# PSUM ring order and issue order of the first-norm spread, the first hidden products and the half-batch normalisations in a pipelined four-layer step

A Trainium2 kernel in raw Bass, reviewed for correctness before it was run.

## The reference

~~~python
import numpy as np
import jax
import jax.numpy as jnp
def _softmax(x, axis=-1):
    return jax.nn.softmax(x, axis=axis)
def _gelu(x):
    return jax.nn.gelu(x, approximate=True)
def _silu(x):
    return jax.nn.silu(x)
def _sigmoid(x):
    return jax.nn.sigmoid(x)
def _layernorm(x, axis=-1, eps=1e-05):
    m = jnp.mean(x, axis=axis, keepdims=True)
    v = jnp.var(x, axis=axis, keepdims=True)
    return (x - m) / jnp.sqrt(v + eps)
def _scatter_add(tgt, idx, src, axis=0):
    return tgt.at[idx].add(src)
def _segment_sum(src, seg, n):
    return jax.ops.segment_sum(src, seg, n)
kernel_name = 'mk_seq_postln_d1_jaxref_r8_62df2b'
def setup_inputs(seed: int=0):
    np.random.seed(seed)
    _w = jnp.asarray
    def _L0_attn_setup():
        import jax, jax.numpy as jnp
        import numpy as np
        NUM_BLOCKS = 4
        B, S, D = (4, 512, 128)
        A, FF = (128, 512)
        LN_EPS = 1e-06
        def _ln(x, s, b):
            m = jnp.mean(x, axis=-1, keepdims=True)
            v = jnp.mean(jnp.square(x - m), axis=-1, keepdims=True)
            return (x - m) * jax.lax.rsqrt(v + LN_EPS) * s + b
        key = jax.random.key(seed)
        ks = jax.random.split(key, 8)
        w = lambda k, shape: jax.random.normal(k, shape, dtype=jnp.float32) * 0.02
        return {'x': jax.random.normal(ks[0], (B, S, D), dtype=jnp.float32), 'Wq': w(ks[1], (NUM_BLOCKS, D, A)), 'bq': jnp.zeros((NUM_BLOCKS, A), jnp.float32), 'Wk': w(ks[2], (NUM_BLOCKS, D, A)), 'bk': jnp.zeros((NUM_BLOCKS, A), jnp.float32), 'Wv': w(ks[3], (NUM_BLOCKS, D, A)), 'bv': jnp.zeros((NUM_BLOCKS, A), jnp.float32), 'Wo': w(ks[4], (NUM_BLOCKS, A, D)), 'bo': jnp.zeros((NUM_BLOCKS, D), jnp.float32), 'ln1_s': jnp.ones((NUM_BLOCKS, D), jnp.float32), 'ln1_b': jnp.zeros((NUM_BLOCKS, D), jnp.float32), 'W1': w(ks[5], (NUM_BLOCKS, D, FF)), 'b1': jnp.zeros((NUM_BLOCKS, FF), jnp.float32), 'W2': w(ks[6], (NUM_BLOCKS, FF, D)), 'b2': jnp.zeros((NUM_BLOCKS, D), jnp.float32), 'ln2_s': jnp.ones((NUM_BLOCKS, D), jnp.float32), 'ln2_b': jnp.zeros((NUM_BLOCKS, D), jnp.float32)}
    _L0_attn_in = _L0_attn_setup()
    def _L0_ffn_setup():
        import jax, jax.numpy as jnp
        import numpy as np
        EPS = 1e-06
        LN_EPS = 1e-05
        def _absmean_core(W):
            gamma = jnp.mean(jnp.abs(W)) + EPS
            Ws = W / gamma
            Wq = jnp.sign(Ws) * jnp.minimum(jnp.round(jnp.abs(Ws)), 1.0)
            return (Wq, gamma)
        @jax.custom_vjp
        def absmean(W):
            return _absmean_core(W)[0]
        def _absmean_fwd(W):
            Wq, gamma = _absmean_core(W)
            return (Wq, gamma)
        def _absmean_bwd(gamma, g):
            return (g / gamma,)
        absmean.defvjp(_absmean_fwd, _absmean_bwd)
        def layernorm(x, w, b, eps=LN_EPS):
            mu = jnp.mean(x, axis=-1, keepdims=True)
            var = jnp.mean((x - mu) ** 2, axis=-1, keepdims=True)
            return (x - mu) * jax.lax.rsqrt(var + eps) * w + b
        key = jax.random.key(seed)
        k1, k2, k3 = jax.random.split(key, 3)
        d, h = (128, 512)
        B, T = (8, 256)
        return {'x': jax.random.normal(k1, (B, T, d), jnp.float32), 'W_fc': jax.random.normal(k2, (h, d), jnp.float32), 'ln_w': jnp.ones((h,), jnp.float32), 'ln_b': jnp.zeros((h,), jnp.float32), 'W_proj': jax.random.normal(k3, (d, h), jnp.float32)}
    _L0_ffn_in = _L0_ffn_setup()
    _d = {'L0_attn_x': _L0_attn_in['x'], 'L0_attn_Wq': _L0_attn_in['Wq'], 'L0_attn_bq': _L0_attn_in['bq'], 'L0_attn_Wk': _L0_attn_in['Wk'], 'L0_attn_bk': _L0_attn_in['bk'], 'L0_attn_Wv': _L0_attn_in['Wv'], 'L0_attn_bv': _L0_attn_in['bv'], 'L0_attn_Wo': _L0_attn_in['Wo'], 'L0_attn_bo': _L0_attn_in['bo'], 'L0_attn_ln1_s': _L0_attn_in['ln1_s'], 'L0_attn_ln1_b': _L0_attn_in['ln1_b'], 'L0_attn_W1': _L0_attn_in['W1'], 'L0_attn_b1': _L0_attn_in['b1'], 'L0_attn_W2': _L0_attn_in['W2'], 'L0_attn_b2': _L0_attn_in['b2'], 'L0_attn_ln2_s': _L0_attn_in['ln2_s'], 'L0_attn_ln2_b': _L0_attn_in['ln2_b'], 'L0_ffn_W_fc': _L0_ffn_in['W_fc'], 'L0_ffn_ln_w': _L0_ffn_in['ln_w'], 'L0_ffn_ln_b': _L0_ffn_in['ln_b'], 'L0_ffn_W_proj': _L0_ffn_in['W_proj']}
    _x0 = _d['L0_attn_x']
    _d['L0_attn_x'] = jax.random.normal(jax.random.fold_in(jax.random.key(seed), 1), (2, 2048, 128), dtype=_x0.dtype)
    del _x0
    return _d
def reference(L0_attn_x, L0_attn_Wq, L0_attn_bq, L0_attn_Wk, L0_attn_bk, L0_attn_Wv, L0_attn_bv, L0_attn_Wo, L0_attn_bo, L0_attn_ln1_s, L0_attn_ln1_b, L0_attn_W1, L0_attn_b1, L0_attn_W2, L0_attn_b2, L0_attn_ln2_s, L0_attn_ln2_b, L0_ffn_W_fc, L0_ffn_ln_w, L0_ffn_ln_b, L0_ffn_W_proj):
    def _L0_attn_ref(x, Wq, bq, Wk, bk, Wv, bv, Wo, bo, ln1_s, ln1_b, W1, b1, W2, b2, ln2_s, ln2_b):
        import jax, jax.numpy as jnp
        import numpy as np
        NUM_BLOCKS = 4
        B, S, D = (4, 512, 128)
        A, FF = (128, 512)
        LN_EPS = 1e-06
        def _ln(x, s, b):
            m = jnp.mean(x, axis=-1, keepdims=True)
            v = jnp.mean(jnp.square(x - m), axis=-1, keepdims=True)
            return (x - m) * jax.lax.rsqrt(v + LN_EPS) * s + b
        for i in range(NUM_BLOCKS):
            residual = x
            q = x @ Wq[i] + bq[i]
            k = x @ Wk[i] + bk[i]
            v = x @ Wv[i] + bv[i]
            Q = jax.nn.elu(q) + 1.0
            K = jax.nn.elu(k) + 1.0
            KV = jnp.einsum('nsh,nsh->nh', K, v, precision='highest')
            Ksum = jnp.sum(K, axis=1)
            Z = 1.0 / (Q * Ksum[:, None, :] + 1e-06)
            V = Q * KV[:, None, :] * Z
            a = jax.nn.gelu(V @ Wo[i] + bo[i])
            a = jax.nn.gelu(a)
            x = _ln(a + residual, ln1_s[i], ln1_b[i])
            residual = x
            h = jax.nn.gelu(x @ W1[i] + b1[i])
            f = jax.nn.gelu(h @ W2[i] + b2[i])
            x = _ln(f + residual, ln2_s[i], ln2_b[i])
        return x
    def _L0_ffn_ref(x, W_fc, ln_w, ln_b, W_proj):
        import jax, jax.numpy as jnp
        import numpy as np
        EPS = 1e-06
        LN_EPS = 1e-05
        def _absmean_core(W):
            gamma = jnp.mean(jnp.abs(W)) + EPS
            Ws = W / gamma
            Wq = jnp.sign(Ws) * jnp.minimum(jnp.round(jnp.abs(Ws)), 1.0)
            return (Wq, gamma)
        @jax.custom_vjp
        def absmean(W):
            return _absmean_core(W)[0]
        def _absmean_fwd(W):
            Wq, gamma = _absmean_core(W)
            return (Wq, gamma)
        def _absmean_bwd(gamma, g):
            return (g / gamma,)
        absmean.defvjp(_absmean_fwd, _absmean_bwd)
        def layernorm(x, w, b, eps=LN_EPS):
            mu = jnp.mean(x, axis=-1, keepdims=True)
            var = jnp.mean((x - mu) ** 2, axis=-1, keepdims=True)
            return (x - mu) * jax.lax.rsqrt(var + eps) * w + b
        h = jnp.einsum('btd,hd->bth', x, absmean(W_fc))
        h = jax.nn.gelu(h, approximate=False)
        h = layernorm(h, ln_w, ln_b)
        return jnp.einsum('bth,dh->btd', h, absmean(W_proj))
    x = L0_attn_x
    x = _layernorm(x + _L0_attn_ref(x, L0_attn_Wq, L0_attn_bq, L0_attn_Wk, L0_attn_bk, L0_attn_Wv, L0_attn_bv, L0_attn_Wo, L0_attn_bo, L0_attn_ln1_s, L0_attn_ln1_b, L0_attn_W1, L0_attn_b1, L0_attn_W2, L0_attn_b2, L0_attn_ln2_s, L0_attn_ln2_b), axis=-1)
    x = _layernorm(x + _L0_ffn_ref(x, L0_ffn_W_fc, L0_ffn_ln_w, L0_ffn_ln_b, L0_ffn_W_proj), axis=-1)
    return x
_drawn_inputs = setup_inputs
def setup_inputs(seed=0):
    import zlib
    import numpy as np
    out = dict(_drawn_inputs(seed))
    spreads = {'L0_attn_bq': (0.0, 2.0),
     'L0_attn_bk': (0.0, 0.8),
     'L0_attn_bv': (0.0, 0.8),
     'L0_attn_bo': (0.0, 0.1),
     'L0_attn_ln1_s': (1.0, 0.2),
     'L0_attn_ln1_b': (0.0, 0.1),
     'L0_attn_b1': (0.0, 0.523),
     'L0_attn_b2': (0.0, 0.1),
     'L0_attn_ln2_s': (1.0, 0.2),
     'L0_attn_ln2_b': (0.0, 0.1),
     'L0_ffn_ln_w': (1.0, 0.2),
     'L0_ffn_ln_b': (0.0, 0.1)}
    factors = {'L0_attn_Wq': 64.0, 'L0_attn_Wk': 8.0, 'L0_attn_Wv': 8.0, 'L0_attn_Wo': 8.0}
    for name, (base, spread) in spreads.items():
        noise = np.random.default_rng([zlib.crc32(name.encode()), seed]).standard_normal(out[name].shape)
        drawn = base * np.exp(spread * noise) if base else spread * noise
        out[name] = jnp.asarray(drawn.astype(out[name].dtype))
    for name, factor in factors.items():
        out[name] = (out[name] * factor).astype(out[name].dtype)
    return out
~~~

## The kernel before

This version passed the check below.

Parts that the change does not touch are left out, as marked.

~~~python
from contextlib import ExitStack
import concourse.bass as bass
from concourse import mybir
P = 128
LAYERS = 4
BATCHES = 2
SEQ = 2048
TOKENS = BATCHES * SEQ
BANK = 512
PAIR = 2 * BANK
PAIRS = TOKENS // PAIR
PAIRS_PER_BATCH = PAIRS // BATCHES
FF = 512
FT = FF // P
ROW = 128
ROWS_PER_PAIR = PAIR // ROW
ROWS = PAIRS_PER_BATCH * ROWS_PER_PAIR
STEPS = LAYERS * BATCHES
LOW = 32
ZEPS = 1e-6
BLOCK_EPS = 1e-6
OUTER_EPS = 1e-5
F32 = mybir.dt.float32
F32R = mybir.dt.float32r
I32 = mybir.dt.int32
ALU = mybir.AluOpType
ACT = mybir.ActivationFunctionType
AX = mybir.AxisListType
WQ, WK, WV, WO, W1, W2 = 0, P, 2 * P, 3 * P, 4 * P, 4 * P + FF
PAR = W2 + FF
BQ, BK, BV, BO, LN1S, LN1B = range(6)
B2, LN2S, LN2B = range(3)
NATT, NOUT = 6, 3
LAYER_COLS = PAR + NATT + NOUT + FT
QKV = 3 * P
RSQRT_STEPS = 9
FOLD_STEPS = 7
RING = 4
ORDER = [("k", 0), ("v", 0), ("q", 0), ("k", 1), ("v", 1), ("q", 1), ("f", 0), ("fold", 0), ("o", 0), ("o", 1),
         ("f", 1), ("c1", 0), ("c2", 0), ("c1", 1), None, ("v1", 0), ("v1", 1), ("r1", 0),
         None, ("r1", 1), ("h", 0, 0), None, ("h", 0, 1), None, ("h", 0, 2), ("h", 0, 3), ("c2", 1), ("r2", 0),
         ("h", 1, 0), ("v2", 1), ("h", 1, 1), ("h", 1, 2), ("h", 1, 3), None, None, ("r2", 1)]
assert len(ORDER) % RING == 0
OF_STEP_BEFORE = ("f", "c2", "v2", "r2")
HIDDEN = [[("h", p, j) for j in range(FT)] for p in range(PAIRS)]
TURNS = [("f2", 2), ("f2+", 2), ("cx", 0), ("cx", 1), ("f2", 3), ("f2+", 3), ("vx", 0), ("c2", 2), ("c2", 3),
         ("rx", 0), ("rx", 1), ("v2", 1)] + HIDDEN[0] + HIDDEN[1]
TURNS += [("r2", 2), ("r2", 3), ("f", 0), ("f+", 0), ("cx", 2), ("cx", 3), ("g", 0), ("vx", 1), ("g", 1), ("f", 1),
          ("rx", 2), ("rx", 3), ("f+", 1), ("rf", 0)] + HIDDEN[2]
TURNS += [("rf", 1)] + HIDDEN[3] + [("cz", 0), ("g", 2), ("f", 2), ("f+", 2), ("rf", 2), ("g", 3), ("f", 3), ("f+", 3)]
TURNS += [("rf", 3), ("cz", 1), ("vz", 0), ("cz", 2), ("cz", 3), ("rz", 0), ("rz", 1), ("vz", 1), ("rz", 2), ("rz", 3)]
LAST = [key for key in TURNS if key[0][-1] != "+"]
def build(nc, x_in, layers_in, fc_in, proj_in, ffn_ln_in, out):
    with ExitStack() as ctx:
        def sb(name, shape, dt=F32):
            return ctx.enter_context(nc.sbuf_tensor(name, shape, dt))
        def sem(name):
            return ctx.enter_context(nc.semaphore(name))
        x = sb("x", [P, TOKENS])
        xh = sb("xh", [P, TOKENS], F32R)
        xl = sb("xl", [P, TOKENS], F32R)
        y = sb("y", [P, TOKENS])
        s = y
        yc = sb("yc", [P, TOKENS])
        h = sb("h", [P, 2, FT * PAIR])
        sq1 = sb("sq1", [P, 2, PAIR])
        sq2 = sb("sq2", [P, 2, PAIR])
        a1 = sb("a1", [P, 2, PAIR])
        a2 = sb("a2", [P, 2, PAIR])
        kw = sb("kw", [P, 2, PAIR])
        qw = sb("qw", [P, 2, PAIR])
        kk = sb("kk", [P, 2, PAIR])
        raw = sb("raw", [P, LAYER_COLS])
        wh = sb("wh", [P, QKV + FF], F32R)
        wl = sb("wl", [P, QKV + FF], F32R)
        w2 = sb("w2", [P, FF])
        wo = sb("wo", [P, P])
        wo_kv = sb("wo_kv", [P, P])
        att = sb("att", [P, NATT])
        outp = sb("outp", [P, NOUT])
        b1 = sb("b1", [P, FT])
        minus_b = sb("minus_b", [P, 2])
        b_plus = sb("b_plus", [P, 2])
        ksum = sb("ksum", [P, PAIRS_PER_BATCH])
        kvsum = sb("kvsum", [P, PAIRS_PER_BATCH])
        fold = sb("fold", [P, FOLD_STEPS])
        bias_o = sb("bias_o", [P, 1])
        vv = sb("vv", [ROWS, ROW])
        tf = sb("tf", [ROWS, ROW])
        ry = sb("ry", [ROWS, ROW])
        mu = sb("mu", [ROWS, ROW])
        rr1 = sb("rr1", [LOW + ROWS, ROW], F32R)
        rr2 = sb("rr2", [LOW + ROWS_PER_PAIR, 2, ROW], F32R)
        rr3 = sb("rr3", [LOW + ROWS, ROW], F32R)
        center = sb("center", [P, P], F32R)
        slide = sb("slide", [P, 2 * ROWS - 1])
        slide_ff = sb("slide_ff", [P, 2 * ROWS - 1])
        ones = sb("ones", [P, P])
        ones_ff = sb("ones_ff", [P, P])
        pick = sb("pick", [LOW + ROWS, ROWS, P], F32R)
        fc = sq2[:, 0, 0:FF]
        proj = sq2[:, 0, FF:2 * FF]
        tern = sq2[:, 1, 0:FF]
        ffn_norm = sb("ffn_norm", [P, 2 * FT])
        tfc = sb("tfc", [P, FF], F32R)
        pw = sb("pw", [P, FF])
        gam = sb("gam", [P, 2, 4])
        cb = sb("cb", [P, 1])
        tile = [ctx.enter_context(nc.psum_tensor(f"tile{n}", [P, PAIR], F32)) for n in range(RING)]
        att_in, w_in, ffn_in, stored = (sem(n) for n in ("att_in", "w_in", "ffn_in", "stored"))
        x_loaded = [sem(f"x_loaded_{p}") for p in range(PAIRS)]
        x_again = [sem(f"x_again_{n}") for n in range(BATCHES)]
        const_ready, zero_ready, g_part = (sem(n) for n in ("const_ready", "zero_ready", "g_part"))
        k_mm, v_mm, q_mm, fold_mm, o_mm, h_mm, f_mm, gam_mm, cb_mm, pw_mm, rf_mm, g_mm = (
            sem(n) for n in ("k_mm", "v_mm", "q_mm", "fold_mm", "o_mm", "h_mm", "f_mm", "gam_mm", "cb_mm", "pw_mm",
                             "rf_mm", "g_mm"))
        k_neg, k_exp, q_exp, s_ln, s_ready, o_once, o_ready, f_ready, h_ready, g_sq, p_out = (
            sem(n) for n in ("k_neg", "k_exp", "q_exp", "s_ln", "s_ready", "o_once", "o_ready", "f_ready", "h_ready",
                             "g_sq", "p_out"))
        att_ready, w_hi, w_lo, w1_hi, w1_lo, w2_ready, b_ready = (
            sem(n) for n in ("att_ready", "w_hi", "w_lo", "w1_hi", "w1_lo", "w2_ready", "b_ready"))
        k_round, k_ready, kv_ready, q_neg, q_round, q_max, folded, bias_ready = (
            sem(n) for n in ("k_round", "k_ready", "kv_ready", "q_neg", "q_round", "q_max", "folded", "bias_ready"))
        tern_step, gam_step, s_sum, moment, y_step = (
            sem(n) for n in ("tern_step", "gam_step", "s_sum", "moment", "y_step"))
        y_ready, y_hi, y_lo, c_mm, yc_ready, sq_ready, var_mm, rsqrt, r_ready, r_mm, x_norm, x_new, x_hi, x_lo = (
            {n: sem(f"{name}_{n}") for n in names} for name, names in (
# ... lines 128 to 142 left out
        def reader(t, key):
# ... lines 144 to 146 left out
            return {
                "k": (k_ready, of_t), "v": (kv_ready, of_t), "q": (q_max, of_t), "o": (o_once, of_t),
                "fold": (bias_ready, t + 1), "h": (h_ready, 2 * FT * t + p * FT + key[-1] + 1),
                "c1": (yc_ready["1"], of_t), "v1": (rsqrt["1"], (of_t - 1) * RSQRT_STEPS + 1),
                "r1": (x_norm["1"], 3 * t + 2 + p), "f": (f_ready, of_b), "c2": (yc_ready["2"], of_b),
                "v2": (rsqrt["2"], (t - 1) * RSQRT_STEPS + 1), "r2": (x_norm["2"], of_b),
            }[kind]
        def last_reader(key):
# ... lines 155 to 226 left out
                for p in range(PAIRS_PER_BATCH):
                    pool.wait_ge(x_new["2"], 2 * (t - 1) + p + 1)
                    pool.tensor_tensor(xl[:, cols(n, p)], x[:, cols(n, p)], xh[:, cols(n, p)].bitcast(F32),
                                       ALU.subtract).then_inc(x_lo["2"], 1)
            with pool.Fori(0, LAYERS - 1) as i:
                low_parts(0, 2 * i + 1)
                low_parts(1, 2 * i + 2)
            low_sums(0, 2 * (STEPS - 2))
            low_sums(1, 2 * (STEPS - 1))
            for p in range(PAIRS):
                pool.wait_ge(h_ready, 2 * FT * STEPS + p * FT + 2)
                if p >= 2:
                    pool.wait_ge(g_mm, 2 * (p - 1))
                pool.tensor_tensor(kw[:, p % 2, :], h[:, p % 2, 0:PAIR], h[:, p % 2, PAIR:2 * PAIR],
                                   ALU.add).then_inc(g_part, 1)
                for j in range(2, FT):
                    pool.wait_ge(h_ready, 2 * FT * STEPS + p * FT + j + 1)
                    pool.wait_ge(g_part, p * (FT - 1) + j - 1)
                    pool.tensor_tensor(kw[:, p % 2, :], kw[:, p % 2, :], h[:, p % 2, j * PAIR:(j + 1) * PAIR],
                                       ALU.add).then_inc(g_part, 1)
        @block.scalar
        def _(act):
            def squares(k, slot, n, p, done, reuse=None):
                act.wait_ge(c_mm[k], done + 1)
                if reuse is not None:
                    act.wait_ge(var_mm[k], reuse)
                act.activation(squares_of[k][:, p, :], tile[slot][:, :], ACT.Square).then_inc(sq_ready[k], 1)
                act.activation(yc[:, cols(n, p)], tile[slot][:, :], ACT.Copy).then_inc(yc_ready[k], 1)
            def step(t, n, layer, attend=True, left=True):
                def exps(p):
                    m = 2 * t + p
                    act.wait_ge(k_mm, m + 1)
                    act.activation(kw[:, p, :], tile[slot_of(("k", p))][:, :], ACT.Relu, bias=minus_b[:, 1:2],
                                   scale=-1.0).then_inc(k_neg, 1)
                    act.wait_ge(k_neg, m + 1)
                    act.activation(kw[:, p, :], kw[:, p, :], ACT.Exp, scale=-1.0).then_inc(k_exp, 1)
                    act.wait_ge(q_mm, m + 1)
                    act.activation(qw[:, p, :], tile[slot_of(("q", p))][:, :], ACT.Relu, bias=minus_b[:, 0:1],
                                   scale=-1.0).then_inc(q_neg, 1)
                    act.wait_ge(q_neg, m + 1)
                    act.activation(qw[:, p, :], qw[:, p, :], ACT.Exp, scale=-1.0).then_inc(q_exp, 1)
                def shares(p):
                    act.wait_ge(folded, t * FOLD_STEPS + 3)
                    act.wait_ge(q_max, 2 * t + p + 1)
                    act.activation(s[:, cols(n, p)], s[:, cols(n, p)], ACT.Ln, bias=1.0,
                                   scale=fold[:, 2:3]).then_inc(s_ln, 1)
                def shares_out(p):
                    act.wait_ge(s_ln, 2 * t + p + 1)
                    act.activation(s[:, cols(n, p)], s[:, cols(n, p)], ACT.Exp, scale=-1.0).then_inc(s_ready, 1)
                if attend:
                    act.preload_act_table_set("natural_log_exp_and_others")
                    act.wait_ge(b_ready, 2 * (layer + 1))
                    exps(0)
                    exps(1)
                    shares(0)
                    shares_out(0)
                    shares(1)
                    shares_out(1)
                def fed(p):
                    act.wait_ge(f_mm, 2 * (t - 1) + p + 1)
                    act.activation(a2[:, p, :], tile[slot_of(("f", p))][:, :], ACT.Gelu_apprx_tanh,
                                   bias=outp[:, B2:B2 + 1]).then_inc(f_ready, 1)
                def up(p, js):
                    for j in js:
                        act.wait_ge(h_mm, 2 * FT * t + p * FT + j + 1)
                        act.activation(h[:, p, j * PAIR:(j + 1) * PAIR], tile[slot_of(("h", p, j))][:, :],
                                       ACT.Gelu_apprx_tanh, bias=b1[:, j:j + 1]).then_inc(h_ready, 1)
                if left:
                    fed(0)
                if attend:
                    act.wait_ge(bias_ready, t + 1)
                    for p in range(2):
                        act.wait_ge(o_mm, 2 * t + p + 1)
                        act.activation(a1[:, p, :], tile[slot_of(("o", p))][:, :], ACT.Gelu_apprx_tanh,
                                       bias=bias_o[:, 0:1]).then_inc(o_once, 1)
                        act.wait_ge(o_once, 2 * t + p + 1)
                        act.activation(a1[:, p, :], a1[:, p, :], ACT.Gelu_apprx_tanh).then_inc(o_ready, 1)
                squares("1", slot_of(("c1", 0)), n, 0, 2 * t)
                if left:
                    squares("2", slot_of(("c2", 0)), 1 - n, 0, 2 * (t - 1))
                squares("1", slot_of(("c1", 1)), n, 1, 2 * t + 1)
                def first_high(p, at, width, turn):
                    c = bank_cols(n, p, at, width)
                    act.wait_ge(x_norm["1"], 3 * t + turn + 1)
                    act.activation(xh[:, c], yc[:, c], ACT.Identity, bias=att[:, LN1B:LN1B + 1]).then_inc(x_hi["1"], 1)
                if left:
                    fed(1)
                if attend:
                    first_high(0, 0, BANK, 0)
                    first_high(0, BANK, BANK, 1)
                    first_high(1, 0, PAIR, 2)
                    up(0, range(FT))
                if left:
                    squares("2", slot_of(("c2", 1)), 1 - n, 1, 2 * (t - 1) + 1)
                if attend:
                    up(1, range(FT))
            step(0, 0, 0, left=False)
            with act.Fori(0, LAYERS - 1) as i:
                step(2 * i + 1, 1, i)
                step(2 * i + 2, 0, i + 1)
            step(STEPS - 1, 1, LAYERS - 1)
            def last_fed(p):
                m = 2 * STEPS - PAIRS + p
                act.wait_ge(f_mm, m + 1)
                act.activation(a2[:, p % 2, :], tile[last_slot_of(("f2", p))][:, :], ACT.Gelu_apprx_tanh,
                               bias=outp[:, B2:B2 + 1]).then_inc(f_ready, 1)
            def last_squares(k, p):
                first = 2 * STEPS - PAIRS if k == "2" else 0
                squares(k, last_slot_of((f"c{k}", p)), p // 2, p % 2, first + p, 1 if k != "2" and p >= 2 else None)
            def last_hidden(p):
                q = p % 2
                for j in range(FT):
                    act.wait_ge(h_mm, 2 * FT * STEPS + p * FT + j + 1)
                    if p >= 2 and j == 0:
                        act.wait_ge(f_mm, 2 * STEPS + p - 1)
                        act.wait_ge(g_part, (p - 1) * (FT - 1))
                    act.activation(h[:, q, j * PAIR:(j + 1) * PAIR], tile[last_slot_of(("h", p, j))][:, :],
                                   ACT.Gelu).then_inc(h_ready, 1)
            def hidden_squares(p):
                q = p % 2
                if p >= 2:
                    act.wait_ge(s_sum, (p - 1) * (FT - 1))
                    act.wait_ge(g_mm, 2 * (p - 1))
                for j, square in enumerate((a1, qw, kk, a2)):
                    act.wait_ge(h_ready, 2 * FT * STEPS + p * FT + j + 1)
                    act.activation(square[:, q, :], h[:, q, j * PAIR:(j + 1) * PAIR], ACT.Square).then_inc(g_sq, 1)
            def projected(p):
                act.wait_ge(f_mm, 2 * STEPS + p + 1)
                act.activation(yc[:, cols(p // 2, p % 2)], tile[last_slot_of(("f", p))][:, :], ACT.Copy).then_inc(p_out, 1)
            last_fed(2)
            last_squares("x", 0)
            last_squares("x", 1)
            last_fed(3)
            last_squares("2", 2)
            last_squares("2", 3)
            last_hidden(0)
            last_hidden(1)
            hidden_squares(0)
            hidden_squares(1)
            projected(0)
            last_squares("x", 2)
            last_squares("x", 3)
            projected(1)
            last_hidden(2)
            hidden_squares(2)
            last_hidden(3)
            hidden_squares(3)
            last_squares("z", 0)
            projected(2)
            projected(3)
            last_squares("z", 1)
            last_squares("z", 2)
            last_squares("z", 3)
        @block.vector
        def _(dve):
            def rsqrt_of(k, call, src, rows, high, low, eps, variance=None):
                base = call * RSQRT_STEPS
                v, f, r = (z[0:rows, :] for z in (vv, tf, ry))
                if variance is None:
                    dve.tensor_scalar(v, src, eps, None, ALU.add).then_inc(rsqrt[k], 1)
                else:
                    variance(rsqrt[k])
                dve.wait_ge(rsqrt[k], base + 1)
                dve.tensor_scalar(r.bitcast(I32), v.bitcast(I32), -0.5, float(0x5F3759DF), ALU.mult,
                                  ALU.add).then_inc(rsqrt[k], 1)
                dve.wait_ge(rsqrt[k], base + 2)
                dve.tensor_tensor(f, r, r, ALU.mult).then_inc(rsqrt[k], 1)
                dve.wait_ge(rsqrt[k], base + 3)
                dve.scalar_tensor_tensor(f, f, -0.5, v, ALU.mult, ALU.mult).then_inc(rsqrt[k], 1)
                dve.wait_ge(rsqrt[k], base + 4)
                dve.scalar_tensor_tensor(r, f, 1.5, r, ALU.add, ALU.mult).then_inc(rsqrt[k], 1)
                dve.wait_ge(rsqrt[k], base + 5)
                dve.tensor_tensor(f, r, r, ALU.mult).then_inc(rsqrt[k], 1)
                dve.wait_ge(rsqrt[k], base + 6)
# ... lines 401 to 452 left out
            def ternary():
                dve.wait_ge(gam_mm, 1)
                sums_of_w = tile[slot_of(("c2", 0))]
                for n, (w, z) in enumerate(((fc, tfc), (proj, pw))):
                    base = 5 * n
# ... lines 458 to 474 left out
            def centered_projection():
                dve.wait_ge(pw_mm, 1)
                for j in range(FT):
                    dve.tensor_tensor(pw[:, j * P:(j + 1) * P], pw[:, j * P:(j + 1) * P], tile[slot_of(("v2", 1))][:, 0:P],
                                      ALU.subtract).then_inc(gam_step, 1)
            def step(t, n, layer, attend=True, left=True, next_layer=None, last=False):
                def keys(p):
                    m = 2 * t + p
# ... lines 483 to 519 left out
                b = 1 - n
                if attend:
                    keys(0)
                    queries(0)
# ... lines 524 to 533 left out
                def second_rsqrt():
                    dve.wait_ge(var_mm["2"], t)
                    rsqrt_of("2", t - 1, tile[slot_of(("v2", 1))][0:ROWS_PER_PAIR, 0:ROW], ROWS_PER_PAIR,
                             rr2[0:ROWS_PER_PAIR, 1, :], rr2[LOW:LOW + ROWS_PER_PAIR, 1, :], BLOCK_EPS)
                def second_norm(p):
                    m = 2 * (t - 1) + p
                    normed("2", cols(b, p), tile[slot_of(("r2", p))][:, :], m + 1, m, outp[:, LN2S:LN2S + 1],
                           outp[:, LN2B:LN2B + 1], None if last else PAIRS + m)
                def first_scaled(p, at, width):
                    c = bank_cols(n, p, at, width)
                    dve.wait_ge(r_mm["1"], 2 * t + p + 1)
                    dve.wait_ge(yc_ready["1"], 2 * t + p + 1)
                    dve.scalar_tensor_tensor(yc[:, c], yc[:, c], att[:, LN1S:LN1S + 1], tile[slot_of(("r1", p))][:, at:at + width],
                                             ALU.mult, ALU.mult).then_inc(x_norm["1"], 1)
                def first_shifted(p, at, width, turn):
# ... lines 549 to 557 left out
                if left:
                    second_sum(0)
                if attend:
                    for p in range(2):
                        dve.wait_ge(o_ready, 2 * t + p + 1)
                        dve.tensor_tensor(y[:, cols(n, p)], a1[:, p, :], x[:, cols(n, p)], ALU.add).then_inc(y_ready["1"], 1)
                if not left:
                    ternary()
                    scaled_projection()
                if attend:
                    for p, rows, rr in ((0, ROWS_PER_PAIR, rr2[:, 0, :]), (1, ROWS, rr1)):
                        dve.wait_ge(var_mm["1"], 2 * t + p + 1)
                        rsqrt_of("1", 2 * t + p, tile[slot_of(("v1", p))][0:rows, 0:ROW], rows, rr[0:rows, :],
                                 rr[LOW:LOW + rows, :], BLOCK_EPS)
                    first_scaled(0, 0, BANK)
                    first_shifted(0, 0, BANK, 0)
                    first_scaled(0, BANK, BANK)
                    first_low(0, 0, BANK, 0)
                    first_shifted(0, BANK, BANK, 1)
                    first_low(0, BANK, BANK, 1)
                    first_scaled(1, 0, PAIR)
                if left:
                    second_sum(1)
                if attend:
                    first_shifted(1, 0, PAIR, 2)
                    first_low(1, 0, PAIR, 2)
                if left:
                    second_norm(0)
                    if attend and n == 1 and next_layer is not None:
                        take_attention(next_layer)
                    second_rsqrt()
                    second_norm(1)
                else:
                    centered_projection()
                if attend and n == 0:
                    if left:
                        dve.wait_ge(x_new["2"], 2 * t)
# ... lines 595 to 622 left out
            def last_second(p):
                m = 2 * STEPS - PAIRS + p
                normed("2", cols(p // 2, p % 2), tile[last_slot_of(("r2", p))][:, :], m + 1, m, outp[:, LN2S:LN2S + 1],
                       outp[:, LN2B:LN2B + 1])
            def outer(p):
# ... lines 628 to 639 left out
            def hidden_rsqrt(p):
# ... lines 641 to 643 left out
                def variance(done):
                    dve.tensor_copy(m, g[:, 0:ROW]).then_inc(moment, 1)
                    dve.tensor_scalar(v, g[:, BANK:BANK + ROW], OUTER_EPS, None, ALU.add).then_inc(moment, 1)
                    dve.wait_ge(moment, 3 * p + 2)
                    dve.tensor_tensor(m, m, m, ALU.mult).then_inc(moment, 1)
# ... lines 649 to 693 left out
        def _(pe):
            def halves(slot):
                return [(tile[slot][:, c * BANK:(c + 1) * BANK], c * BANK) for c in range(PAIR // BANK)]
            def part(n, p, at):
                return slice(n * SEQ + p * PAIR + at, n * SEQ + p * PAIR + at + BANK)
            def centered(k, slot, n, p, ready):
                for dst, at in halves(slot):
# ... lines 701 to 739 left out
            def step(t, n, layer, attend=True, left=True):
                def absent(key):
                    return key is None or not (left if key[0] in OF_STEP_BEFORE else attend)
                def free(key):
                    at = ORDER.index(key) - RING
                    while absent(ORDER[at]) if at >= 0 else ORDER[at] is None:
                        at -= RING
                    earlier = ORDER[at]
                    if at < 0 and earlier[0] == "r2":
                        pe.wait_ge(x_hi["2"], 2 * t + earlier[1] + 1)
                    elif at < 0 and earlier[0] == "v2":
                        pass
                    elif at < 0:
# ... lines 753 to 756 left out
                def product(slots, w0s, p, done, hi, lo):
                    for half in range(PAIR // BANK):
                        for slot, w0 in zip(slots, w0s):
                            dst, at = halves(slot)[half]
# ... lines 761 to 771 left out
                def qkv(p):
                    for name, w0, done in (("k", WK, k_mm), ("v", WV, v_mm), ("q", WQ, q_mm)):
                        product([free((name, p))], [w0], p, done, lambda half: (x_hi["2"], 2 * t + p + 1),
                                lambda half: (x_lo["2"], 2 * t + p + 1))
                def up(p, js):
                    pe.wait_ge(w1_lo, 2 * layer + 2)
                    product([free(("h", p, j)) for j in js], [QKV + j * P for j in js], p, h_mm,
                            lambda half: (x_hi["1"], 3 * t + (half + 1 if p == 0 else 3)),
                            lambda half: (x_lo["1"], 3 * t + (half + 1 if p == 0 else 3)))
                def down(p, half):
                    if half == 0:
                        free(("f", p))
                        pe.wait_ge(h_ready, 2 * FT * (t - 1) + (p + 1) * FT)
                    dst, at = halves(slot_of(("f", p)))[half]
                    for j in range(FT):
                        mm = pe.matmul(dst, w2[:, j * P:(j + 1) * P], h[:, p, j * PAIR + at:j * PAIR + at + BANK],
                                       start=(j == 0), stop=(j == FT - 1))
                    if half == 1:
                        mm.then_inc(f_mm, 1)
                def attention_out():
                    slot = free(("fold", 0))
                    pe.wait_ge(folded, (t + 1) * FOLD_STEPS)
                    pe.matmul(tile[slot][:, 0:1], wo[:, :], fold[:, 5:6], start=True, stop=True).then_inc(fold_mm, 1)
                    for p in range(2):
                        slot = free(("o", p))
                        pe.wait_ge(s_ready, 2 * t + p + 1)
                        for dst, at in halves(slot):
                            mm = pe.matmul(dst, wo_kv[:, :], s[:, part(n, p, at)], start=True, stop=True)
                        mm.then_inc(o_mm, 1)
                def first_variance(p):
                    slot = free(("v1", p))
                    joint = p == 1 and left
                    rows = ROWS if p == 1 else ROWS_PER_PAIR
                    dst = tile[slot][0:rows, 0:ROW]
                    if joint:
                        pe.wait_ge(sq_ready["2"], 2 * (t - 1) + 1)
                        mean_rows(dst, slide, rows, sq2[:, 0, :], ROWS_PER_PAIR, True, False)
                    pe.wait_ge(sq_ready["1"], 2 * t + p + 1)
                    mean_rows(dst, slide, rows, sq1[:, p, :], 0, not joint, True).then_inc(var_mm["1"], 1)
                def second_variance():
                    slot = free(("v2", 1))
                    pe.wait_ge(sq_ready["2"], 2 * (t - 1) + 2)
                    mean_rows(tile[slot][0:ROWS_PER_PAIR, 0:ROW], slide, ROWS_PER_PAIR, sq2[:, 1, :], 0,
                              True, True).then_inc(var_mm["2"], 1)
                def first_rstd(p):
                    slot = free(("r1", p))
                    pe.wait_ge(r_ready["1"], 2 * (2 * t + p + 1))
                    if p == 0:
                        mm = spread(slot, rr2[:, 0, :], ROWS_PER_PAIR, 0)
                    else:
                        mm = spread(slot, rr1[:, :], ROWS, 0)
                    mm.then_inc(r_mm["1"], 1)
                def second_rstd(p):
                    slot = free(("r2", p))
                    if p == 0:
                        pe.wait_ge(r_ready["1"], 4 * (t + 1))
                        mm = spread(slot, rr1[:, :], ROWS, ROWS_PER_PAIR)
                    else:
                        pe.wait_ge(r_ready["2"], 2 * t)
                        mm = spread(slot, rr2[:, 1, :], ROWS_PER_PAIR, 0)
                    mm.then_inc(r_mm["2"], 1)
                def first_centered(p):
                    centered("1", free(("c1", p)), n, p, 2 * t + p + 1)
                def second_centered(p):
                    centered("2", free(("c2", p)), 1 - n, p, 2 * (t - 1) + p + 1)
                if attend:
                    pe.wait_ge(w_lo, layer + 1)
                    qkv(0)
                    qkv(1)
                if left:
                    pe.wait_ge(w2_ready, 2 * (layer if attend and n == 0 else layer + 1) if attend else 2 * LAYERS)
                    down(0, 0)
                    down(0, 1)
                if attend:
                    attention_out()
                if left:
                    down(1, 0)
                else:
                    weight_sums(free(("c2", 0)))
                first_centered(0)
                if left:
                    second_centered(0)
                first_centered(1)
                if not left:
                    projected_ln_b(free(("f", 1)))
                first_variance(0)
                first_variance(1)
                first_rstd(0)
                if left:
                    down(1, 1)
                if attend:
                    first_rstd(1)
                    up(0, [0, 1])
                    up(0, [2])
                    up(0, [3])
                if left:
                    second_centered(1)
                    second_rstd(0)
                if attend:
                    up(1, [0])
                if left:
                    second_variance()
                else:
                    projection_means(free(("v2", 1)))
                if attend:
                    up(1, [1])
                    up(1, [2])
                    up(1, [3])
                if left:
                    second_rstd(1)
            step(0, 0, 0, left=False)
            pe.wait_ge(gam_step, 3 + 2 * FT)
            with pe.Fori(0, LAYERS - 1) as i:
                step(2 * i + 1, 1, i)
                step(2 * i + 2, 0, i + 1)
            step(STEPS - 1, 1, LAYERS - 1)
            def last(key):
                kind, p = key[0], key[1]
                n, q = p // 2, p % 2
                if kind in ("f", "f+", "f2", "f2+"):
                    half = int(kind[-1] == "+")
                    name, weights, ready = ("f2", w2, 2 * FT * (STEPS - 1) + (q + 1) * FT) if kind[:2] == "f2" else (
                        "f", pw, 2 * FT * STEPS + (p + 1) * FT)
                    slot = last_slot_of((name, p))
                    if half == 0:
                        freed(slot, (name, p))
                        pe.wait_ge(h_ready, ready)
                    dst, at = halves(slot)[half]
                    for j in range(FT):
                        mm = pe.matmul(dst, weights[:, j * P:(j + 1) * P], h[:, q, j * PAIR + at:j * PAIR + at + BANK],
                                       start=(j == 0), stop=(j == FT - 1))
                    if half == 1:
                        mm.then_inc(f_mm, 1)
                    return
                slot = last_slot_of(key)
                freed(slot, key)
                if kind == "h":
                    j = key[2]
                    for dst, at in halves(slot):
                        c = part(n, q, at)
                        pe.wait_ge(x_hi["x"], p + 1)
                        pe.matmul(dst, tfc[:, j * P:(j + 1) * P], xh[:, c], start=True, stop=False)
                        pe.wait_ge(x_lo["x"], p + 1)
                        mm = pe.matmul(dst, tfc[:, j * P:(j + 1) * P], xl[:, c], start=False, stop=True)
                    mm.then_inc(h_mm, 1)
                elif kind == "g":
                    pe.wait_ge(g_part, (p + 1) * (FT - 1))
                    pe.wait_ge(s_sum, (p + 1) * (FT - 1))
                    for bank, src in enumerate((kw, a1)):
                        mean_rows(tile[slot][0:ROWS_PER_PAIR, bank * BANK:bank * BANK + ROW], slide_ff, ROWS_PER_PAIR,
                                  src[:, q, :], 0, True, True).then_inc(g_mm, 1)
                elif kind == "rf":
                    pe.wait_ge(r_ready["g"], 2 * (p + 1))
                    spread(slot, rr2[:, q, :], ROWS_PER_PAIR, 0).then_inc(rf_mm, 1)
                else:
                    k = kind[1]
                    first = 2 * STEPS - PAIRS if k == "2" else 0
                    if kind[0] == "c":
                        centered(k, slot, n, q, first + p + 1)
                    elif kind[0] == "v":
                        for q in range(2):
                            pe.wait_ge(sq_ready[k], first + 2 * p + q + 1)
                            mm = mean_rows(tile[slot][0:ROWS, 0:ROW], slide, ROWS, squares_of[k][:, q, :],
                                           q * ROWS_PER_PAIR, q == 0, q == 1)
                        mm.then_inc(var_mm[k], 1)
                    else:
                        pe.wait_ge(r_ready[k], 2 * (STEPS if k == "2" else n + 1))
                        spread(slot, (rr1, rr3)[n][:, :], ROWS, q * ROWS_PER_PAIR).then_inc(r_mm[k], 1)
            def freed(slot, key):
                at = LAST.index(key) - RING
                if at >= 0:
                    pe.wait_ge(*last_reader(LAST[at]))
                    return
                while ORDER[at] is None:
                    at -= RING
                pe.wait_ge(*reader(STEPS - 1, ORDER[at]))
            for key in TURNS:
                last(key)
def kernel(**inputs):
# ... lines 951 to 969 left out
    args = [nc.dram_tensor(n, v.shape, mybir.dt.from_np(v.dtype), kind="ExternalInput").ap() for n, v in arrays.items()]
    out = nc.dram_tensor("out_t", (P, TOKENS), F32, kind="ExternalOutput").ap()
# ... lines 972 to 975 left out
~~~

## The change

The change lets TensorE start the first two hidden products of pair 0 before it issues the reciprocal-deviation spread of pair 1. `ORDER` is rearranged so that `("h", 0, 0)` and `("h", 0, 1)` take the slots freed by the variance tiles, and `("r1", 1)` takes the slot of `("f", 1)`. ScalarE writes the first half of `xh` before it evacuates `("f", 1)`, so the early products find their input sooner.

~~~diff
--- before.py
+++ after.py
@@ -37,10 +37,10 @@
 FOLD_STEPS = 7
 RING = 4
 ORDER = [("k", 0), ("v", 0), ("q", 0), ("k", 1), ("v", 1), ("q", 1), ("f", 0), ("fold", 0), ("o", 0), ("o", 1),
          ("f", 1), ("c1", 0), ("c2", 0), ("c1", 1), None, ("v1", 0), ("v1", 1), ("r1", 0),
-         None, ("r1", 1), ("h", 0, 0), None, ("h", 0, 1), None, ("h", 0, 2), ("h", 0, 3), ("c2", 1), ("r2", 0),
-         ("h", 1, 0), ("v2", 1), ("h", 1, 1), ("h", 1, 2), ("h", 1, 3), None, None, ("r2", 1)]
+         None, ("h", 0, 0), ("h", 0, 1), None, ("r1", 1), ("h", 0, 2), ("h", 0, 3), ("c2", 1), ("r2", 0),
+         ("h", 1, 0), ("v2", 1), ("h", 1, 1), ("h", 1, 2), ("h", 1, 3), None, None, None, ("r2", 1)]
 assert len(ORDER) % RING == 0
 OF_STEP_BEFORE = ("f", "c2", "v2", "r2")
 HIDDEN = [[("h", p, j) for j in range(FT)] for p in range(PAIRS)]
 TURNS = [("f2", 2), ("f2+", 2), ("cx", 0), ("cx", 1), ("f2", 3), ("f2+", 3), ("vx", 0), ("c2", 2), ("c2", 3),
@@ -308,12 +308,13 @@
                 def first_high(p, at, width, turn):
                     c = bank_cols(n, p, at, width)
                     act.wait_ge(x_norm["1"], 3 * t + turn + 1)
                     act.activation(xh[:, c], yc[:, c], ACT.Identity, bias=att[:, LN1B:LN1B + 1]).then_inc(x_hi["1"], 1)
+                if attend:
+                    first_high(0, 0, BANK, 0)
                 if left:
                     fed(1)
                 if attend:
-                    first_high(0, 0, BANK, 0)
                     first_high(0, BANK, BANK, 1)
                     first_high(1, 0, PAIR, 2)
                     up(0, range(FT))
                 if left:
@@ -858,11 +859,10 @@
                 first_variance(1)
                 first_rstd(0)
                 if left:
                     down(1, 1)
-                if attend:
+                    up(0, [0, 1])
                     first_rstd(1)
-                    up(0, [0, 1])
                     up(0, [2])
                     up(0, [3])
                 if left:
                     second_centered(1)
~~~

## The check

The check is the build for the chip, then a run in the instruction-level simulator with its race detector on. The run must end, and the outputs must be finite and agree with the reference within bounds. The ways it can end:

A. it passes
B. a data race: two accesses to the same memory (SBUF, PSUM or DRAM) that nothing orders, a PSUM bank conflict among them
C. a semaphore race: a wait that different increments can meet, or an increment or clear that is not ordered with a wait and can change what the wait sees
D. deadlock or hang: instructions wait on each other for ever, whether the build finds the cycle, the simulator stops, or the run times out
E. NaN or inf turns up in an output or on the way
F. wrong values: finite, but they differ from the reference by more than the check allows
G. a read of memory that was never written or still holds another tile's data, or an access out of bounds
H. the build refuses the kernel: no space, an operand or instruction that the hardware rules do not allow, or a check of the builder such as low-precision accumulation
I. the chip stops the program with an error

## The review, before the run

**Ring arithmetic.** The new `ORDER` still has 36 entries, so `assert len(ORDER) % RING == 0` holds. The slots by index mod 4 are:
- h00 (19) is in slot 3, h01 (20) in slot 0, r1_1 (22) in slot 2.
- h02 (23) is in slot 3, h03 (24) in slot 0, c2_1 (25) in slot 1, r2_0 (26) in slot 2.
- h10 (27) is in slot 3, v2_1 (28) in slot 0, h11 (29) in slot 1, h12 (30) in slot 2, h13 (31) in slot 3, r2_1 (35) in slot 3.

All engines shown address tiles through `slot_of`, so they move together.

**Predecessors in a full step.**
- h00 waits for v1_0 and h01 for v1_1, both through `rsqrt["1"]`.
- r1_1 skips the two `None` entries and waits for f1 through `f_ready`.
- h02 and h03 wait for `h_ready` of h00 and h01.
- c2_1 skips index 21 and waits for r1_0.

The `None` entry at 14 still protects f1 while `down(1, 0)` and `down(1, 1)` are split. Safe.

**Wrap-around.** k0 now follows v2_1 and takes the `pass` branch. This is covered because `second_rstd(1)`, earlier on the same PE queue, waits `r_ready["2"]`, which follows the read of v2_1. At the end of step 0, `pe.wait_ge(gam_step, 3 + 2 * FT)` covers the other use of that slot. Safe.

**ScalarE order in a full step.** `first_high(0, 0, BANK, 0)` needs `x_norm["1"]` at 3t+1, which needs r1_0 but not r1_1. `fed(1)` then needs `f_mm` from `down(1, 1)`, which PE issues before `up(0, [0, 1])`. The third `first_high` needs r1_1, and PE can issue that after f1 is evacuated. No cycle when `left` and `attend` are both true.

**The guard in PE's `step`: the place of least trust.** The edit removes the line `if attend:` that followed `down(1, 1)`. The block now reads `if left:`, then `down(1, 1)`, `up(0, [0, 1])`, `first_rstd(1)`, `up(0, [2])`, `up(0, [3])`. These calls belong to the current step's attention half, but now depend on whether a previous step is pending. The prologue is `step(0, 0, 0, left=False)` with `attend=True`, so PE skips all of them at t = 0.

The other engines do not skip their counterparts at t = 0:
- VectorE runs `first_scaled(1, 0, PAIR)` and waits `r_mm["1"]` for 2*0+1+1 = 2. Only `first_rstd` increments this semaphore. `first_rstd(0)` gives 1, and the second increment is never issued.
- ScalarE runs `first_high(1, 0, PAIR, 2)` and waits `x_norm["1"]` for 3. The two half-width scalings of pair 0 give 2, and the third increment is the scaling on which VectorE is stuck.
- PE goes on to `up(1, [0])`. `free(("h", 1, 0))` finds `at` = 27-4 = 23, which is `("h", 0, 2)`. Since `attend` is true it is not absent, so PE waits `h_ready` for 3. The value is 0, because the products that would raise `h_mm` were skipped. Without that wait, `x_hi["1"]` for 3 would stop PE as well.

PE waits on ScalarE, ScalarE on VectorE, and VectorE on a matmul later than anything PE can reach. GpSimd waits on `x_new["2"]`, which also never rises. The prologue never ends.

**Could something fail earlier?** Up to `first_rstd(0)` in step 0, PE issues the same work with the same slots and waits as before. The ScalarE move does not alter step 0, since `fed(1)` is absent there. The re-slotted tiles, h00, h01 and r1_1 among them, are never written before the stop. No new operand shape, dtype or allocation appears, so neither a build refusal nor a new race is expected before the stall. Numerics are untouched.

Chances: A 2%, B 2%, C 1%, D 93%, E 0%, F 1%, G 0%, H 1%, I 0%.

Forecast: D

## The result

The version deadlocked.

~~~text
DeadlockException: Deadlock detected!
simulate(): machine quiescent with 15 timeline(s) still parked — deadlock:
  core 0 I-138: parked on SemWait { wait: SyncWait { sync_type: semaphore, id: 160, ant_name: Some("y_hi_2"), wait_mode: sem_ge_reg, wait_value: None, wait_reg: Some("Pool_tmp_135") }, receive_overhead_ns: 35 }
  core 0 I-140: parked on DeviceAcquire { device: Engine { engine: Pool, component: WAIT_STAGE }, role: OTHER, parts: DeviceParts { mask: 65535, mode: 0 } }
  core 0 I-2056: parked on SemWait { wait: SyncWait { sync_type: semaphore, id: 133, ant_name: Some("h_ready"), wait_mode: sem_ge_imm, wait_value: Some(3), wait_reg: None }, receive_overhead_ns: 12 }
  core 0 I-257: parked on SemWait { wait: SyncWait { sync_type: semaphore, id: 192, ant_name: Some("x_norm_1"), wait_mode: sem_ge_imm, wait_value: Some(3), wait_reg: None }, receive_overhead_ns: 8 }
  core 0 I-259: parked on DeviceAcquire { device: Engine { engine: Activation, component: WAIT_STAGE }, role: OTHER, parts: DeviceParts { mask: 65535, mode: 0 } }
  core 0 I-261: parked on DeviceAcquire { device: Engine { engine: Activation, component: WAIT_STAGE }, role: OTHER, parts: DeviceParts { mask: 65535, mode: 0 } }
  core 0 I-263: parked on DeviceAcquire { device: Engine { engine: Activation, component: WAIT_STAGE }, role: OTHER, parts: DeviceParts { mask: 65535, mode: 0 } }
  core 0 I-265: parked on DeviceAcquire { device: Engine { engine: Activation, component: WAIT_STAGE }, role: OTHER, parts: DeviceParts { mask: 65535, mode: 0 } }
  core 0 I-267: parked on DeviceAcquire { device: Engine { engine: Activation, component: WAIT_STAGE }, role: OTHER, parts: DeviceParts { mask: 65535, mode: 0 } }
  core 0 I-269: parked on DeviceAcquire { device: Engine { engine: Activation, component: WAIT_STAGE }, role: OTHER, parts: DeviceParts { mask: 65535, mode: 0 } }
  core 0 I-271: parked on DeviceAcquire { device: Engine { engine: Activation, component: WAIT_STAGE }, role: OTHER, parts: DeviceParts { mask: 65535, mode: 0 } }
  core 0 I-273: parked on DeviceAcquire { device: Engine { engine: Activation, component: WAIT_STAGE }, role: OTHER, parts: DeviceParts { mask: 65535, mode: 0 } }
  core 0 I-3730: parked on SemWait { wait: SyncWait { sync_type: semaphore, id: 141, ant_name: Some("w2_ready"), wait_mode: sem_ge_reg, wait_value: None, wait_reg: Some("SP_tmp_67") }, receive_overhead_ns: 0 }
  core 0 I-873: parked on SemWait { wait: SyncWait { sync_type: semaphore, id: 188, ant_name: Some("r_mm_1"), wait_mode: sem_ge_imm, wait_value: Some(2), wait_reg: None }, receive_overhead_ns: 11 }
[cut]
~~~

## The repair

A later version passed the same check. Against the failing version:

~~~diff
--- before.py
+++ after.py
@@ -33,19 +33,19 @@
 NATT, NOUT = 6, 3
 LAYER_COLS = PAR + NATT + NOUT + FT
 QKV = 3 * P
 RSQRT_STEPS = 9
 FOLD_STEPS = 7
 RING = 4
 ORDER = [("k", 0), ("v", 0), ("q", 0), ("k", 1), ("v", 1), ("q", 1), ("f", 0), ("fold", 0), ("o", 0), ("o", 1),
          ("f", 1), ("c1", 0), ("c2", 0), ("c1", 1), None, ("v1", 0), ("v1", 1), ("r1", 0),
          None, ("h", 0, 0), ("h", 0, 1), None, ("r1", 1), ("h", 0, 2), ("h", 0, 3), ("c2", 1), ("r2", 0),
-         ("h", 1, 0), ("v2", 1), ("h", 1, 1), ("h", 1, 2), ("h", 1, 3), None, None, None, ("r2", 1)]
+         ("h", 1, 0), ("v2", 1), ("h", 1, 1), ("h", 1, 2), None, None, ("h", 1, 3), None, ("r2", 1)]
 assert len(ORDER) % RING == 0
 OF_STEP_BEFORE = ("f", "c2", "v2", "r2")
 HIDDEN = [[("h", p, j) for j in range(FT)] for p in range(PAIRS)]
 TURNS = [("f2", 2), ("f2+", 2), ("cx", 0), ("cx", 1), ("f2", 3), ("f2+", 3), ("vx", 0), ("c2", 2), ("c2", 3),
          ("rx", 0), ("rx", 1), ("v2", 1)] + HIDDEN[0] + HIDDEN[1]
 TURNS += [("r2", 2), ("r2", 3), ("f", 0), ("f+", 0), ("cx", 2), ("cx", 3), ("g", 0), ("vx", 1), ("g", 1), ("f", 1),
           ("rx", 2), ("rx", 3), ("f+", 1), ("rf", 0)] + HIDDEN[2]
 TURNS += [("rf", 1)] + HIDDEN[3] + [("cz", 0), ("g", 2), ("f", 2), ("f+", 2), ("rf", 2), ("g", 3), ("f", 3), ("f+", 3)]
 TURNS += [("rf", 3), ("cz", 1), ("vz", 0), ("cz", 2), ("cz", 3), ("rz", 0), ("rz", 1), ("vz", 1), ("rz", 2), ("rz", 3)]
@@ -309,20 +309,21 @@
                     c = bank_cols(n, p, at, width)
                     act.wait_ge(x_norm["1"], 3 * t + turn + 1)
                     act.activation(xh[:, c], yc[:, c], ACT.Identity, bias=att[:, LN1B:LN1B + 1]).then_inc(x_hi["1"], 1)
                 if attend:
                     first_high(0, 0, BANK, 0)
                 if left:
                     fed(1)
                 if attend:
                     first_high(0, BANK, BANK, 1)
+                    up(0, [0, 1])
                     first_high(1, 0, PAIR, 2)
-                    up(0, range(FT))
+                    up(0, [2, 3])
                 if left:
                     squares("2", slot_of(("c2", 1)), 1 - n, 1, 2 * (t - 1) + 1)
                 if attend:
                     up(1, range(FT))
             step(0, 0, 0, left=False)
             with act.Fori(0, LAYERS - 1) as i:
                 step(2 * i + 1, 1, i)
                 step(2 * i + 2, 0, i + 1)
             step(STEPS - 1, 1, LAYERS - 1)
@@ -570,22 +571,22 @@
                         dve.wait_ge(var_mm["1"], 2 * t + p + 1)
                         rsqrt_of("1", 2 * t + p, tile[slot_of(("v1", p))][0:rows, 0:ROW], rows, rr[0:rows, :],
                                  rr[LOW:LOW + rows, :], BLOCK_EPS)
                     first_scaled(0, 0, BANK)
                     first_shifted(0, 0, BANK, 0)
                     first_scaled(0, BANK, BANK)
                     first_low(0, 0, BANK, 0)
                     first_shifted(0, BANK, BANK, 1)
                     first_low(0, BANK, BANK, 1)
+                if left:
+                    second_sum(1)
+                if attend:
                     first_scaled(1, 0, PAIR)
-                if left:
-                    second_sum(1)
-                if attend:
                     first_shifted(1, 0, PAIR, 2)
                     first_low(1, 0, PAIR, 2)
                 if left:
                     second_norm(0)
                     if attend and n == 1 and next_layer is not None:
                         take_attention(next_layer)
                     second_rsqrt()
                     second_norm(1)
                 else:
@@ -854,18 +855,19 @@
                     second_centered(0)
                 first_centered(1)
                 if not left:
                     projected_ln_b(free(("f", 1)))
                 first_variance(0)
                 first_variance(1)
                 first_rstd(0)
                 if left:
                     down(1, 1)
+                if attend:
                     up(0, [0, 1])
                     first_rstd(1)
                     up(0, [2])
                     up(0, [3])
                 if left:
                     second_centered(1)
                     second_rstd(0)
                 if attend:
                     up(1, [0])
~~~

## Which parts matter

Each of these was run through the same check:

- the repair without its part at lines 318 to 319 (from `first_high(1, 0, PAIR, 2)`) of the failing version: passed the check
- only the part of the repair at lines 863 to 863 (from `up(0, [0, 1])`) of the failing version: failed with a data race ("PsumBankConflict: PSUM bank conflict (core 0): PE WRITE(tile3) and the earlier Activation READ(tile3) both use PSUM bank 6, partitions 0-31, and nothing orders them: the earlier instruction is Activation instruction #31 and engine PE is only synchronized with Activation instructions through #30. Two engines may not access one 2048-byte PSUM bank within the same 32-partition quadrant at the same time, reads included and whether or not their bytes overlap (here partitions 0-127 on Activation and 0-127 on PE): the bank is one single-ported RAM per partition")
- the repair without its part at lines 42 to 42 (from `("h", 1, 0), ("v2", 1), ("h", 1, 1), ("h", 1, 2), ("h", 1, 3), None, N`) of the failing version: failed with a data race ("PsumBankConflict: PSUM bank conflict (core 0): PE WRITE(tile3) and the earlier Activation READ(tile3) both use PSUM bank 6, partitions 0-31, and nothing orders them: the earlier instruction is Activation instruction #31 and engine PE is only synchronized with Activation instructions through #30. Two engines may not access one 2048-byte PSUM bank within the same 32-partition quadrant at the same time, reads included and whether or not their bytes overlap (here partitions 0-127 on Activation and 0-127 on PE): the bank is one single-ported RAM per partition")
- the repair without its part at lines 579 to 579 (from `first_scaled(1, 0, PAIR)`) of the failing version: failed with a data race ("RaceCondition: Single-core race (core 0) / READ(yc) without proper synchronization with prior op WRITE(yc) which is DVE instruction #79, but this READ is only synchronized with DVE instructions through #78. / Prior Instruction I-874 : DVE TensorScalarPtr wait:S[yc_ready_1]>=2 out=[dt.float32@yc_set+1024:[[4096, 128], [1, 1024]]] in=[dt.float32@yc_set+1024:[[4096, 128], [1, 1024]], dt.float32@att_set+4:[[6, 128], [1, 1]], dt.float32@tile2_set:[[1024, 128], [1, 1024]]] op0=AluOpType.mult reverse0=False op1=AluOpType.mult reverse1=False apply_transpose=Fals")
- only the part of the repair at lines 42 to 42 (from `("h", 1, 0), ("v2", 1), ("h", 1, 1), ("h", 1, 2), ("h", 1, 3), None, N`) of the failing version: deadlocked, as before
- only the part of the repair at lines 318 to 319 (from `first_high(1, 0, PAIR, 2)`) of the failing version: deadlocked, as before

## Why

**The fault.** The change deletes `if attend:` after `down(1, 1)` in TensorE's `step`. The calls `up(0, [0, 1])`, `first_rstd(1)`, `up(0, [2])` and `up(0, [3])` therefore fall under `if left:`. They belong to the current step's attention half, and the prologue is `step(0, 0, 0, left=False)`. TensorE skips all four at t = 0, while ScalarE and VectorE still run their counterparts under `if attend`.

**Where each engine stops at t = 0:**
- VectorE, after the two half scalings of pair 0, reaches `first_scaled(1, 0, PAIR)`. It waits for `r_mm["1"]` at 2*0 + 1 + 1 = 2. `first_rstd(0)` supplied 1. The second increment sits in `first_rstd(1)`, which TensorE passed over. The log shows `r_mm_1` at 2.
- ScalarE reaches `first_high(1, 0, PAIR, 2)` and waits for `x_norm["1"]` at 3. The half scalings gave 2, and the third increment is the scaling on which VectorE is stuck. The log shows `x_norm_1` at 3, with eight activations queued behind it. Eight is the number that `up(0, range(FT))` and `up(1, range(FT))` issue.
- TensorE goes on to `up(1, [0])`. `free(("h", 1, 0))` looks at index 27 - 4 = 23, `("h", 0, 2)`, and waits for `h_ready` at 3. Every `h_ready` increment comes after ScalarE's blocked `first_high`. The log shows `h_ready` at 3.

TensorE waits for ScalarE, ScalarE for VectorE, and VectorE for a matmul that is never issued. The GpSimd and SP entries fit engines held up downstream.

**What cures it.** Line 863 puts `if attend:` back, so all four calls are issued at t = 0. The run with only this part gets past the deadlock. The runs with only line 42, or only lines 318 to 319, deadlock as before.

**A second fault behind it.** With only line 863 the run fails with a PSUM conflict on `tile3`. In the failing `ORDER`, `("h", 1, 3)` is index 31, slot 3, and `("r2", 1)` is index 35, also slot 3. In a full step `("r2", 1)` waits for that hidden product's reader, but in step 0 it is absent.

At t = 1 the first tile in slot 3 is `("k", 1)`, index 3. For a negative index `free` tests only `ORDER[at] is None`, not `absent`. It therefore finds `("r2", 1)` and waits on `x_hi["2"]`, which says nothing of the hidden tile. `("q", 0)` steps back from -2 to -6 and waits for `("h", 1, 2)`. ScalarE issues 31 activations in step 0, the last of them on `("h", 1, 3)`. The tool reports a read that is #31 and synchronisation through #30.

The version before was ordered because its `("h", 1, 3)` was index 32, the tile that `("k", 0)` waited for. Line 42 moves it to index 33, so `("v", 0)` waits for it before `("k", 1)` writes. Slot 3 then last held `("h", 1, 0)`, read earlier on the same queue. This is a real ordering, and the repair without line 42 shows the conflict again.

**The other parts.** The repair without lines 318 to 319 passed, so that split of `up` is not needed to pass the check.

The run without line 579 reports a race on `yc`. The printed move changes the order only when `left` is true, yet the writer waits `yc_ready_1` for 2, which is step 0. Most likely only the deletion half of the move was withheld, so the call stood twice. The second call would then read `yc` without waiting for the first. That is inference, since the source of that run is not printed.

Lines 863 and 42 alone were not run, so the evidence does not settle whether the order of `second_sum(1)` and `first_scaled` matters.

## On a chip

The deadlock would hang a chip too: by the code, TensorE never issues the matmul that raises `r_mm["1"]` to 2, and the Trainium skill's "Debugging Trainium Hangs" lists unsatisfiable semaphore waits as a cause of hangs. The conflict on `tile3` would also do harm if the two accesses met: the skill's "PSUM — Partial Sum Buffer" says a collision on one bank and quadrant raises an error and that colliding readers mostly get wrong data.

## The review in hindsight

The forecast was right. The deciding step was to run TensorE's `step` with the prologue's flags, `left=False` and `attend=True`, and to compare each skipped call with its counterparts on the other engines. The three values it worked out, `r_mm["1"]` at 2, `x_norm["1"]` at 3 and `h_ready` at 3, are those in the log.

It has a real gap, though. Under "Wrap-around" it examined only `("k", 0)` and wrote "Safe." Its list of predecessors is for "a full step"; for step 0 it worked out that of `("h", 1, 0)` alone. Its own slot list put `("h", 1, 3)` and `("r2", 1)` both in slot 3. It did not ask what `("k", 1)` waits for when step 0 leaves `("r2", 1)` out. The line `while absent(ORDER[at]) if at >= 0 else ORDER[at] is None:` shows that absence is ignored across the wrap. That would have exposed the PSUM conflict hidden behind the deadlock.

It also said that GpSimd waits on `x_new["2"]`, while the log shows `y_hi_2`.

## What to carry to other kernels

When calls move under another guard in a pipelined kernel, run every engine's code with the flags of the first and last trips and match each wait to an increment that is still issued. When a ring of PSUM slots is reordered, check the wrap from a partial step into the next: a tile that the partial step omits cannot stand in for the real last user of its slot. A deadlock can hide a later race, so finish the slot check even after the first fault is found.
